# A change to a kernel

A Trainium2 kernel in raw Bass. Each change is traced through the code before it is run; then its result is given, and at the end why.

## The inputs

The reference program's inputs, by name, type and shape:

~~~text
x: float32 [10000, 512]
src: int32 [5000]
dst: int32 [5000]
edge_attr_64: float32 [5000, 64]
L0_gnn_W_e: float32 [64, 512]
L0_gnn_b_e: float32 [512]
L0_gnn_W1: float32 [512, 1024]
L0_gnn_b1: float32 [1024]
L0_gnn_g1: float32 [1024]
L0_gnn_beta1: float32 [1024]
L0_gnn_W2: float32 [1024, 512]
L0_gnn_b2: float32 [512]
L0_gnn_g2: float32 [512]
L0_gnn_beta2: float32 [512]
L0_gnn_eps: float32 []
L0_ffn_controller: float32 [512, 16, 4]
L0_ffn_f1: float32 [512, 16, 4, 32]
L0_ffn_f2: float32 [16, 4, 32, 512]
~~~

## The kernel

This version passes the check below. Parts that the changes do not touch are left out, as marked.

~~~python
import numpy as np
import concourse.bass as bass
from concourse import mybir
from contextlib import ExitStack
F32 = mybir.dt.float32
F32R = mybir.dt.float32r
I32 = mybir.dt.int32
ALU = mybir.AluOpType
ACT = mybir.ActivationFunctionType
AX = mybir.AxisListType
N, H = 10000, 512
E, ED = 5000, 64
P = 128
KH = H // P
F = 2 * H
KF = F // P
EPS = 1e-5
EP, ET = 125, 40
EW = 4
EN = ET // EW
# ... lines 21 to 26 left out
SUB = 4
RT = CW // SUB
GT = 16
NE, NS, FF = 16, 4, 32
ES = NE * NS
GB = P // GT
TB = 8
BW = TB * P
# ... lines 35 to 40 stand in the diff
    eng.wait_ge(*met)
    for sem, value in found:
        eng.wait_ge(sem, value)
def edge_aggregate(nc, sem, psum, ident, x, src, dst, edge_attr, W_e, b_e, agg, W1, w1, vectors, vec, w2):
    with ExitStack() as ctx:
        def sb(name, shape, dt=F32):
            return ctx.enter_context(nc.sbuf_tensor(name, shape, dt))
        zeros = sb("zeros", [P, ZC])
        web = sb("web", [ED + 1, H])
        before = sb("before", [P, EW * EP])
        trash, mhalf = sb("trash", [P, EW]), sb("mhalf_e", [P, EW])
        scol, dcol = sb("scol", [P, ET], I32), sb("dcol", [P, ET], I32)
        ea = sb("ea", [EP, ET, ED])
# ... lines 54 to 56 left out
        eaT = sb("eaT", [ED + 1, 2, EW * EP])
        xg = sb("xg", [P, XW * EW, H])
        st, mv = sb("est", [P, ET, 6]), sb("emv", [P, ET, 2])
        ve, rs, nb = sb("eve", [P, ET]), sb("ers", [P, ET]), sb("enb", [P, ET])
        sel = [[sb(f"sel{i}_{j}", [P, (j + 1) * EP], F32R) for j in range(EW)] for i in range(3)]
# ... lines 62 to 68 stand in the diff
        lds, ldd, lde = sem("src_loaded"), sem("dst_loaded"), sem("attr_loaded")
        gat = [sem(f"rows_gathered{i}") for i in range(XW)]
        sca = sem("rows_added")
        zr, dcf, drp, sl, ct = sem("zeros_ready"), sem("dstf"), sem("dst_row_psum"), sem("sel_ready"), sem("cnt_ready")
        aw, gn, ix = sem("away_ready"), sem("gone_ready"), sem("idx_ready")
        bst, bag, vpe, rst, nbr = sem("estats"), sem("emeanvar"), sem("evar_eps"), sem("erstd"), sem("emean_rstd")
        prr, msr, mhr, mlr = sem("pre_ready"), sem("msg_ready"), sem("msg_hi_ready"), sem("msg_lo_ready")
        tpr, etr, emr, cpr, cbr = sem("ea_transposed"), sem("eaT_ready"), sem("emb_ready"), sem("comb_psum"), sem("comb_ready")
# ... lines 77 to 84 left out
        with nc.Block() as block:
            @block.sync
            def _(sp):
                sp.wait_ge(const, 2)
                sp.dma_start(scol[0:EP, :], src.rearrange("(p i) -> p i", i=ET)).then_inc(lds, 16)
                sp.dma_start(dcol[0:EP, :], dst.rearrange("(p i) -> p i", i=ET)).then_inc(ldd, 16)
                attr = edge_attr.rearrange("(p i) d -> p i d", i=ET)
                for p0, p1 in ((0, EP // 16 * 16), (EP // 16 * 16, EP)):
                    sp.dma_start(ea[p0:p1, :, :], attr[p0:p1]).then_inc(lde, 16)
                sp.dma_start(web[0:ED, :], W_e).then_inc(wld, 16)
                sp.dma_start(web[ED:ED + 1, :], b_e.rearrange("(a n) -> a n", a=1)).then_inc(wld, 16)
# ... lines 96 to 106 left out
                sp.dma_start(vec["eps"][:, :], vectors["eps"].rearrange("(a n) -> a n", a=1).to_broadcast([P, 1]))\
                    .then_inc(vld, 16)
                sp.wait_ge(vld, 16 * len(vec))
                sp.wait_ge(sca, 16 * ET)
            @block.scalar
            def _(act):
                def attributes(w):
# ... lines 114 to 120 stand in the diff
                        act.wait_ge(prr, t + 1)
                        nc.scalar.activation(xg[0:EP, s, :], xg[0:EP, s, :], ACT.Relu, bias=nb[0:EP, t:t + 1]).then_inc(msr, 1)
                        act.wait_ge(msr, t + 1)
                        if w >= 2:
                            act.wait_ge(cpr, EW * (w - 1))
                        nc.scalar.activation(mhi[0:EP, t % (2 * EW), :], xg[0:EP, s, :], ACT.Copy).then_inc(mhr, 1)
                def collect(w):
                    if w >= 2:
# ... lines 129 to 135 stand in the diff
                    if w + 1 < EN:
                        attributes(w + 1)
                    if w >= 1:
                        collect(w - 1)
                    messages(w)
                collect(EN - 1)
            @block.gpsimd
            def _(pool):
                nc.gpsimd.memset(scol[:, :], 0).then_inc(const, 1)
                nc.gpsimd.iota(dcol[:, :].rearrange("p (w i) -> p w i", i=EW), pattern=[[0, EN], [P, EW]], base=N,
                               channel_multiplier=1).then_inc(const, 1)
                nc.gpsimd.memset(before[:, :], 1.0).then_inc(const, 1)
                pool.wait_ge(const, 3)
                nc.gpsimd.affine_select(out=before[:, :], in_=before[:, :], compare_op=ALU.is_gt, fill=0.0,
                                        base=(EW - 1) * EP, pattern=[[-1, EW * EP]], channel_multiplier=1).then_inc(const, 1)
# ... lines 151 to 154 left out
                nc.gpsimd.memset(eaT[ED:ED + 1, :, :], 1.0).then_inc(const, 1)
# ... lines 156 to 166 left out
                def root(w):
                    a, b = w * EW, (w + 1) * EW
                    pool.wait_ge(vpe, w + 1)
                    nc.gpsimd.tensor_tensor(rs[0:EP, a:b], ve[0:EP, a:b], mhalf[0:EP, :], ALU.pow).then_inc(rst, 1)
                def scatter(w):
# ... lines 172 to 174 left out
                    for t in window(w):
                        pool.wait_ge(cbr, t + 1)
                        nc.gpsimd.indirect_dma_start(
                            out=agg, out_offset=bass.IndirectOffsetOnAxis(ap=idx[:, t:t + 1], axis=0),
                            in_=comb[:, t % (2 * EW), :], in_offset=None, compute_op=ALU.add).then_inc(sca, 16)
# ... lines 180 to 193 left out
            def _(dve):
                nc.vector.memset(zeros[:, :], 0.0).then_inc(zr, 1)
                nc.vector.memset(comb[:, :, :], 0.0).then_inc(zr, 1)
# ... lines 197 to 201 left out
                def matches(w):
                    a, b = w * EW, (w + 1) * EW
                    dve.wait_ge(drp, w + 1)
                    if w >= 3:
                        dve.wait_ge(cpr, EW * (w - 2))
                    for t in window(w):
                        i = t % EW
                        nc.vector.tensor_scalar(sel[w % 3][i][0:EP, :], drow[0:EP, 0:(i + 1) * EP],
                                                dcolf[0:EP, t:t + 1], None, ALU.is_equal).then_inc(sl, 1)
                    nc.vector.tensor_tensor(away[:, a:b], trash[:, :], dcolf[:, a:b], ALU.subtract).then_inc(aw, 1)
                    for t in window(w):
                        i = t % EW
                        dve.wait_ge(sl, t + 1)
                        nc.vector.tensor_tensor_reduce(out=scr[i][0:EP, :], in0=sel[w % 3][i][0:EP, :].bitcast(F32),
                                                       in1=before[0:EP, (EW - 1 - i) * EP:EW * EP], scale=1.0, scalar=0.0,
                                                       op0=ALU.mult, op1=ALU.max, accum_out=cnt[0:EP, t:t + 1]).then_inc(ct, 1)
                    dve.wait_ge(aw, w + 1)
                    dve.wait_ge(ct, b)
                    nc.vector.tensor_tensor(gone[:, a:b], away[:, a:b], cnt[:, a:b], ALU.mult).then_inc(gn, 1)
                    dve.wait_ge(gn, w + 1)
                    nc.vector.tensor_tensor(idx[:, a:b], gone[:, a:b], dcolf[:, a:b], ALU.add).then_inc(ix, 1)
                def statistics(w):
                    a, b = w * EW, (w + 1) * EW
                    dve.wait_ge(gat[w % XW], 16 * EW * (w // XW + 1))
                    for t in window(w):
                        nc.vector.bn_stats(st[0:EP, t, :], xg[0:EP, slot(t), :]).then_inc(bst, 1)
                    for t in window(w):
                        dve.wait_ge(bst, t + 1)
                        nc.vector.bn_aggr(mv[0:EP, t, :], st[0:EP, t, :]).then_inc(bag, 1)
                    dve.wait_ge(bag, b)
                    nc.vector.tensor_scalar_add(ve[0:EP, a:b], mv[0:EP, a:b, 1], EPS).then_inc(vpe, 1)
                def combine(w):
                    a, b = w * EW, (w + 1) * EW
                    dve.wait_ge(rst, w + 1)
                    nc.vector.scalar_tensor_tensor(out=nb[0:EP, a:b], in0=mv[0:EP, a:b, 0], scalar=-1.0, in1=rs[0:EP, a:b],
                                                   op0=ALU.mult, op1=ALU.mult).then_inc(nbr, 1)
                    dve.wait_ge(nbr, w + 1)
# ... lines 239 to 245 stand in the diff
                    for t in window(w):
                        dve.wait_ge(mhr, t + 1)
# ... lines 248 to 262 stand in the diff
                dve.wait_ge(w1l, KH)
# ... lines 264 to 274 stand in the diff
                        pe.wait_ge(sl, EW * w)
                    for t in window(w):
                        j = t % EW
                        last = nc.tensor.transpose(drow[0:EP, j * EP:(j + 1) * EP], dcolf[0:EP, t:t + 1].to_broadcast([EP, EP]),
                                                   ident[0:EP, 0:EP])
                    last.then_inc(drp, 1)
                def embed(w):
# ... lines 282 to 302 stand in the diff
                spread(0)
                pe.wait_ge(lde, 32)
# ... lines 305 to 318 stand in the diff
    dve.wait_ge(hi_done, k + 1)
    nc_v.tensor_tensor(lo[:, k, :], whole[:, k, :], hi[:, k, :].bitcast(F32), ALU.subtract).then_inc(lo_done, 1)
def product(nc, out, w_hi, w_lo, a_hi, a_lo, chunks, m, ready=None):
    cols = slice(m * P, (m + 1) * P)
    for k in range(chunks):
# ... lines 324 to 327 left out
        last = nc.tensor.matmul(out, w_lo[:, k, cols], a_hi[:, k, :], start=False, stop=(k == chunks - 1))
    return last
def gnn_up(nc, sem, psum, ident, mhalf, x, agg, w1, vec, h1T, stats1, W2, w2):
    with ExitStack() as ctx:
        def sb(name, shape, dt=F32):
            return ctx.enter_context(nc.sbuf_tensor(name, shape, dt))
# ... lines 334 to 340 left out
        ve, rs, rse = sb("ve", [P, SUB]), sb("rs", [P, SUB]), sb("rse", [P, SUB])
# ... lines 342 to 344 left out
        tb, mb = psum[0:KH], psum[4:8]
# ... lines 346 to 357 left out
        def chunks(eng, body):
# ... lines 359 to 364 left out
        def static(c, least):
            return isinstance(c, int) and c < least
        with nc.Block() as block:
            @block.sync
            def _(sp):
                def load(c, b):
                    if not static(c, 2):
                        sp.wait_ge(hrd, (c - 1) * SUB)
                    for table, to, done in ((x, xt, ldx), (agg, at, lda)):
                        rows = table[span(c), :].rearrange("(j p) h -> p j h", p=RT)
                        for p0, p1 in ((0, RT // 16 * 16), (RT // 16 * 16, RT)):
                            sp.dma_start(to[b][p0:p1, :, :], rows[p0:p1]).then_inc(done[b], 16)
# ... lines 377 to 400 left out
            def _(pool):
                def root(c, b):
                    pool.wait_ge(vpe, c + 1)
                    nc.gpsimd.tensor_tensor(rs[0:RT, :], ve[0:RT, :], mhalf[0:RT, 0:SUB], ALU.pow).then_inc(rst, 1)
# ... lines 405 to 491 left out
            def _(pe):
                def turn(c, b):
                    if static(c, 1):
                        for j in range(SUB):
                            pe.wait_ge(hrd, j + 1)
                            for k in range(KH):
                                last = nc.tensor.transpose(tb[k][:, j * RT:(j + 1) * RT],
# ... lines 499 to 504 left out
                    for k in range(KH):
                        for j in range(SUB):
                            last = nc.tensor.transpose(tb[k][:, j * RT:(j + 1) * RT], ht[0:RT, j, k * P:(k + 1) * P],
# ... lines 508 to 535 left out
def gnn_down(nc, sem, psum, mhalf, h1T, vec, w2, h2T, stats1, stats2):
    with ExitStack() as ctx:
        def sb(name, shape, dt=F32):
            return ctx.enter_context(nc.sbuf_tensor(name, shape, dt))
        whi, wlo = w2["hi"], w2["lo"]
        b2c, gc, bc = vec["b2"], vec["g1"], vec["beta1"]
        mv, ve, rs = sb("mv1", [P, KF, 2]), sb("ve1", [P, KF]), sb("rs1", [P, KF])
# ... lines 543 to 558 left out
        def static(c, least):
            return isinstance(c, int) and c < least
        def chunks(eng, body):
# ... lines 562 to 568 left out
        with nc.Block() as block:
# ... lines 570 to 623 left out
            def _(act):
                act.wait_ge(nrm[5], 1)
                def nonlinear(c, b):
# ... lines 627 to 630 left out
                    for k in range(KF):
# ... lines 632 to 638 left out
                        nc.scalar.activation(ahi[b][:, k, :], aw[:, k, :], ACT.Copy).then_inc(hir, 1)
                def evict(c, b):
# ... lines 641 to 643 left out
                    for m in range(KH):
                        act.wait_ge(mmr, c * KH + m + 1)
                        nc.scalar.activation(h2o[b][:, m, :], psum[(4 * b + m)][:, 0:CW], ACT.Identity,
# ... lines 647 to 657 left out
            def _(pe):
                def multiply(c, b):
                    if not static(c, 1):
                        pe.wait_ge(lor, (c + 1) * KF)
                    for m in range(KH):
                        if not static(c, 2):
                            pe.wait_ge(evr, (c - 2) * KH + m + 1)
                        part = (lambda k: pe.wait_ge(lor, k + 1)) if static(c, 1) and m == 0 else None
                        product(nc, psum[4 * b + m][:, 0:CW], whi, wlo, ahi[b], alo[b], KF, m, part).then_inc(mmr, 1)
                chunks(pe, multiply)
def mixture(nc, sem, psum, ident, mhalf, x, h2T, x1d, vec, controller, f1, f2, out, stats2):
    with ExitStack() as ctx:
        def sb(name, shape, dt=F32):
            return ctx.enter_context(nc.sbuf_tensor(name, shape, dt))
        f1s = sb("f1s", [P, KH, ES * FF])
        f2s = sb("f2s", [P, NE, H])
        cts = sb("controller_s", [P, KH, 2 * ES])
        yT = sb("yT", [P, KH, ES, TB * GB])
        ibd = sb("inner_bd", [P, NE, TB, NS, GB])
# ... lines 677 to 684 left out
        ve, rs = sb("vex", [P, 1]), sb("rsx", [P, 1])
        xn = sb("xn2", [P, H])
        xhi = [sb(f"xn2_hi{i}", [P, H], F32R) for i in range(2)]
        xlo = [sb(f"xn2_lo{i}", [P, H], F32R) for i in range(2)]
# ... lines 689 to 695 stand in the diff
        x1b = [sb(f"x1_back{i}", [P, H]) for i in range(2)]
        rep = sb("rep", [P, QB * P], F32R)
        eye = sb("eye", [P, ES], F32R)
        repf = x1b[0]
# ... lines 700 to 707 stand in the diff
        cst, cstv = sem("ffn_const"), sem("ffn_const_v")
        ldh = [sem(f"h2_loaded{i}") for i in range(2)]
        ldx = [sem(f"x_loaded{i}") for i in range(2)]
        x1s = [sem(f"x1_stored{i}") for i in range(2)]
# ... lines 712 to 715 left out
        xnr, xhr, xlr, t2, xTr = sem("xn2_ready"), sem("xn2_hi_r"), sem("xn2_lo_r"), sem("xn2_transposed"), sem("xn2T_ready")
        pnr = sem("perm_new_ready")
        lgp, lgr, mxr, pTr = sem("logits_psum"), sem("logits_ready"), sem("max_ready"), sem("permT_ready")
        ptp, pbr, yp, yr = sem("perm_transposed"), sem("perm_bd_ready"), sem("y_psum"), sem("y_ready")
        inp, inv, ina = sem("inner_psum"), sem("inner_ready_v"), sem("inner_ready_a")
        rp, rr, ip, ihr, ilr = sem("r_psum"), sem("r_ready"), sem("inter_psum"), sem("inter_hi_r"), sem("inter_lo_r")
        fp, otr = sem("final_psum"), sem("out_ready")
        CONSTV = GT + 8
        def static(c, least):
            return isinstance(c, int) and c < least
        def row(k, j):
            if isinstance(k, int) and k * TB + j >= (NB - 1) * TB:
                return N - BW + (k - (NB - 1)) * BW + j * P
# ... lines 729 to 731 left out
        def blocks(eng, body):
            for k in range(NB + 1):
                body(k if k < NB else None, k - 1 if k > 0 else None)
        UNITS = TB * QB
        QE = NE // QB
        def exists(k, j):
            return k is not None and not (isinstance(k, int) and k == NB - 1 and j >= TB)
        def schedule(front, back):
            if front is not None and static(front, 1):
# ... lines 741 to 751 left out
            for m in range(TB):
                new, next_ = exists(front, m + 2), exists(front, m + 1)
                u = m * QB
                if front is not None:
                    yield "spread", m
                if back is not None and m == 0:
# ... lines 758 to 769 left out
                    yield "rows", m
                    yield "inner", 3
                    yield "unit", u + 2
                    yield "low", u + 2
                    if next_:
                        yield "logits", m + 1
# ... lines 776 to 783 stand in the diff
                    yield "unit", u + 1
                    yield "low", u + 1
                    yield "unit", u + 2
# ... lines 787 to 790 left out
                    yield "low", u + 3
                    if new:
                        yield "stats", m + 2
# ... lines 794 to 815 stand in the diff
                    yield "norm", m + 2
                if exists(front, m + 3 + (m + 1) % 2):
                    yield "silu", ((m + 4) // 2, (m % 2) * KH // 2, (m % 2 + 1) * KH // 2)
                if back is not None:
                    yield "final", m
                    yield "result", m
            if front is not None:
                yield "inner", 0
        def relu(op, q, s, *more):
            return op(ibd[32 * s:32 * s + 32, QE * q:QE * q + QE, :, s, :],
                      bD[q % 2][32 * s:32 * s + 32, 0:QE * TB * GB].rearrange("p (e j g) -> p e j g", e=QE, g=GB), *more)
        def unit_of(kb, u):
            return kb * UNITS + u
        def block_of(q, k, kb):
            return k if q == 0 else kb
        with nc.Block() as block:
            @block.sync
            def _(sp):
                def load_weights(i):
                    if i < KH:
                        sp.dma_start(f1s[:, i, :], f1[i * P:(i + 1) * P].rearrange("p e s f -> p (e s f)")).then_inc(wf1, 16)
                    elif i < KH + F2P:
                        es = slice((i - KH) * (NE // F2P), (i - KH + 1) * (NE // F2P))
# ... lines 839 to 864 left out
                def body(k, kb):
# ... lines 866 to 873 left out
                    if k is None:
                        for b in range(2):
                            sp.wait_ge(ots[b], 16 * (TB // 2) * (NB - 1))
# ... lines 877 to 890 left out
                for b in range(2):
                    sp.wait_ge(ots[b], 16 * (TB // 2) * NB)
            @block.gpsimd
            def _(pool):
# ... lines 895 to 897 left out
                nc.gpsimd.iota(pidx[:, :], pattern=[[0, 1]], base=0, channel_multiplier=1).then_inc(cst, 1)
# ... lines 899 to 903 left out
                pool.wait_ge(cstv, 1)
                nc.gpsimd.affine_select(out=repf[:, :], in_=repf[:, :], compare_op=ALU.is_ge, fill=0.0, base=0,
                                        pattern=[[1, QB * P]], channel_multiplier=-GB).then_inc(cst, 1)
                pool.wait_ge(cst, 5)
                nc.gpsimd.affine_select(out=repf[:, :], in_=repf[:, :], compare_op=ALU.is_ge, fill=0.0, base=GB - 1,
                                        pattern=[[-1, QB * P]], channel_multiplier=GB).then_inc(cst, 1)
                def root(k, j):
                    t = k * TB + j
                    pool.wait_ge(vpe, t + 1)
                    nc.gpsimd.tensor_tensor(rs[:, :], ve[:, :], mhalf[:, 0:1], ALU.pow).then_inc(rst, 1)
                def split(k, j):
                    t = k * TB + j
                    free = [] if static(t, 2) else [(yp, (t - 1) * KH)]
                    wait_apart(pool, (cst, 6), (xnr, t + 1), *free)
                    nc.gpsimd.tensor_copy(xhi[j % 2][:, :], xn[:, :]).then_inc(xhr, 1)
                    pool.wait_ge(xhr, t + 1)
                    nc.gpsimd.tensor_tensor(xlo[j % 2][:, :], xn[:, :], xhi[j % 2][:, :].bitcast(F32),
                                            ALU.subtract).then_inc(xlr, 1)
# ... lines 922 to 926 left out
                def body(k, kb):
                    for what, n in schedule(k, kb):
                        if what == "spread" and kb is None:
                            keep(k, n)
                        if what == "rows" and k is not None:
                            keep(k, n)
                        if what == "stats":
                            root(k, n)
                        if what == "norm":
# ... lines 936 to 938 left out
            def _(dve):
                norm_constants(nc, dve, None, gc, bc, stats2, mv2, ve2, rs2, sc, sh, nrm, KH, None)
                nc.vector.memset(repf[:, :], 1.0).then_inc(cstv, 1)
                for t in range(GT):
                    nc.vector.memset(tie[:, t:t + 1], float(np.linspace(0.0, 1e-6, GT, dtype=np.float32)[t])).then_inc(cstv, 1)
# ... lines 944 to 955 stand in the diff
                    t = k * TB + j
                    dve.wait_ge(t1, t + 1)
                    dve.wait_ge(ldx[j % 2], by2(t, j % 2, 16))
                    nc.vector.tensor_tensor(x1[j % 2][:, :], x1[j % 2][:, :], bA[:, :], ALU.add).then_inc(x1r, 1)
                def statistics(k, j):
                    t = k * TB + j
                    dve.wait_ge(x1r, t + 1)
                    nc.vector.bn_stats(st[:, :], x1[j % 2][:, :]).then_inc(bst, 1)
                    wait_apart(dve, (cstv, CONSTV), (bst, t + 1))
                    nc.vector.bn_aggr(mv[:, :], st[:, :]).then_inc(bag, 1)
                    dve.wait_ge(bag, t + 1)
                    nc.vector.tensor_scalar_add(ve[:, :], mv[:, 1:2], EPS).then_inc(vpe, 1)
                def normalize(k, j):
                    t = k * TB + j
                    dve.wait_ge(rst, t + 1)
                    if not static(t, 1):
                        dve.wait_ge(t2, t)
                        dve.wait_ge(xlr, t)
                    nc.vector.tensor_scalar(xn[:, :], x1[j % 2][:, :], mv[:, 0:1], rs[:, 0:1],
                                            ALU.subtract, ALU.mult).then_inc(xnr, 1)
                def select(k, j):
# ... lines 977 to 979 left out
                    nc.vector.tensor_tensor(lg3, bL.rearrange("p (g t) -> p g t", t=GT),
                                            tie[:, :].unsqueeze(1).to_broadcast([P, GB, GT]), ALU.add).then_inc(lgr, 1)
# ... lines 982 to 987 left out
                    nc.vector.tensor_tensor(pn[j % 2][:, :].rearrange("p (g t) -> p g t", t=GT), lg3,
                                            mx[:, :].unsqueeze(2).to_broadcast([P, GB, GT]), ALU.is_equal).then_inc(pnr, 1)
                def spread(k, j):
                    t = k * TB + j
# ... lines 992 to 999 stand in the diff
                    if not static(t, 1):
                        dve.wait_ge(fp, t * QB)
                    nc.vector.tensor_tensor(rbd[:, :, :], bA[:, :].rearrange("p (b t) -> p b t", t=P),
                                            mrt[:, :].unsqueeze(1).to_broadcast([P, QB, P]), ALU.mult).then_inc(rr, 1)
                def inter_low(kb, u):
                    q = unit_of(kb, u)
                    dve.wait_ge(ihr, q + 1)
                    if not static(q, QB):
                        dve.wait_ge(fp, q - QB + 1)
                    nc.vector.tensor_tensor(ilo[u % QB][:, :], bI[u % QB][:, :], ihi[u % QB][:, :].bitcast(F32),
                                            ALU.subtract).then_inc(ilr, 1)
                def result(kb, j):
                    t = kb * TB + j
                    dve.wait_ge(fp, (t + 1) * QB)
                    dve.wait_ge(ldb[j % 2], by2(t, j % 2, 16))
                    nc.vector.tensor_tensor(x1b[j % 2][:, :], bA[:, :], x1b[j % 2][:, :], ALU.add).then_inc(otr, 1)
                def body(k, kb):
                    for what, n in schedule(k, kb):
                        if what == "turn_g":
                            new_tile(k, n)
                        if what == "stats":
                            statistics(k, n)
                        if what == "norm":
                            normalize(k, n)
                        if what == "select":
                            select(k, n)
                        if what == "spread":
                            spread(k, n)
                        if what == "low":
                            inter_low(kb, n)
                        if what == "rows":
                            back_rows(kb, n)
                        if what == "result":
                            result(kb, n)
                        if what == "inner":
                            dve.wait_ge(inp, block_of(n, k, kb) * QB + n + 1)
                            for s in range(0, NS, 2):
                                relu(nc.vector.tensor_scalar_max, n, s, 0.0).then_inc(inv, 1)
                blocks(dve, body)
            @block.scalar
            def _(act):
                act.wait_ge(nrm[5], 1)
                def nonlinear(k, p, c0, c1):
                    pair = k * (TB // 2) + p
                    act.wait_ge(ldh[p % 2], by2(pair, p % 2, 16))
# ... lines 1045 to 1067 stand in the diff
                            if not static(q, QB):
                                act.wait_ge(fp, q - QB + 1)
                            nc.scalar.activation(ihi[n % QB][:, :], bI[n % QB][:, :], ACT.Copy).then_inc(ihr, 1)
                        if what == "turn_x":
# ... lines 1072 to 1075 left out
                            nc.scalar.activation(xT[:, :, :], bB[:, :].rearrange("p (k n) -> p k n", n=P),
                                                 ACT.Copy).then_inc(xTr, 1)
                        if what == "inner":
                            act.wait_ge(inp, block_of(n, k, kb) * QB + n + 1)
                            for s in range(1, NS, 2):
                                relu(nc.scalar.activation, n, s, ACT.Relu).then_inc(ina, 1)
                blocks(act, body)
            @block.tensor
            def _(pe):
                def turn_g(k, kb, j):
# ... lines 1086 to 1089 left out
                    if kb is not None and not (static(kb, 1) and j == 2):
                        pe.wait_ge(otr, kb * TB + j - 2)
                    for c in range(KH):
                        last = nc.tensor.transpose(bA[:, c * P:(c + 1) * P],
                                                   h2[(j // 2) % 2][:, c, (j % 2) * P:(j % 2 + 1) * P], ident[:, :])
                    last.then_inc(t1, 1)
                def turn_x(k, j):
                    t = k * TB + j
                    pe.wait_ge(xnr, t + 1)
                    if not static(t, 1):
                        pe.wait_ge(pbr, t)
                    for c in range(KH):
                        last = nc.tensor.transpose(bB[:, c * P:(c + 1) * P], xn[:, c * P:(c + 1) * P], ident[:, :])
                    last.then_inc(t2, 1)
                def logits(k, j):
                    t = k * TB + j
                    pe.wait_ge(xTr, t + 1)
                    if static(t, 1):
                        pe.wait_ge(wctl, 32)
                        pe.wait_ge(cstv, CONSTV)
                    for c in range(KH):
                        last = nc.tensor.matmul(bL, cts[:, c, :], xT[:, c, :], start=(c == 0), stop=(c == KH - 1))
                    last.then_inc(lgp, 1)
                def turn_p(k, j):
# ... lines 1114 to 1135 stand in the diff
                    if not static(kb * TB + j, 1):
                        pe.wait_ge(otr, kb * TB + j)
                    pe.wait_ge(pTr, kb * TB + j + 1)
                    for b in range(QB):
# ... lines 1140 to 1147 stand in the diff
                        pe.wait_ge(inv, (kb * QB + b + 1) * 2)
                        pe.wait_ge(ina, (kb * QB + b + 1) * 2)
                    if not static(q, QB):
                        pe.wait_ge(ilr, q - QB + 1)
                    for i in range(NS):
                        e = QE * b + i
                        last = nc.tensor.matmul(bI[b][32 * i:32 * i + 32, :],
                                                ibd[:, e, j, :, :].rearrange("p s g -> p (s g)"), f2s[:, e, :],
                                                start=True, stop=True)
                    last.then_inc(ip, 1)
                def final(kb, j):
                    pe.wait_ge(rr, kb * TB + j + 1)
                    for b in range(QB):
                        pe.wait_ge(ilr, unit_of(kb, j * QB + b) + 1)
                        nc.tensor.matmul(bA[:, :], rbd[:, b, :], ihi[b][:, :], start=(b == 0), stop=False)
                        nc.tensor.matmul(bA[:, :], rbd[:, b, :], ilo[b][:, :], start=False, stop=(b == QB - 1))\
                            .then_inc(fp, 1)
                def inner(k, q):
                    if q == 0:
                        if static(k, 1):
                            pe.wait_ge(wf1, 16 * KH)
                        pe.wait_ge(yr, (k + 1) * TB * KH)
                    else:
                        if q >= 2:
                            pe.wait_ge(inv, (k * QB + q - 1) * 2)
                            pe.wait_ge(ina, (k * QB + q - 1) * 2)
                    for e in range(QE * q, QE * q + QE):
                        for c in range(KH):
                            for s in range(NS):
                                es = e * NS + s
                                last = nc.tensor.matmul(
                                    bD[q % 2][32 * s:32 * s + 32, (e % QE) * 64:(e % QE) * 64 + 64],
                                    f1s[:, c, es * FF:(es + 1) * FF], yT[:, c, es, :],
                                    start=(c == 0), stop=(c == KH - 1))
                    last.then_inc(inp, 1)
                def body(k, kb):
                    for what, n in schedule(k, kb):
                        if what == "turn_g":
                            turn_g(k, kb, n)
                        if what == "turn_x":
                            turn_x(k, n)
                        if what == "logits":
# ... lines 1190 to 1203 stand in the diff
                            inner(block_of(n, k, kb), n)
                blocks(pe, body)
def gnn_mixture(nc, x, src, dst, edge_attr, W_e, b_e, W1, b1, g1, beta1, W2, b2, g2, beta2, eps,
                controller, f1, f2, out):
# ... lines 1208 to 1210 left out
    x1d = nc.dram_tensor("x1", [NB * BW, H], F32, kind="Internal").ap()
    with ExitStack() as ctx:
        psum = [ctx.enter_context(nc.psum_tensor(f"bank{i}", [P, 512], F32)) for i in range(8)]
        ident = ctx.enter_context(nc.sbuf_tensor("ident", [P, P], F32))
        mhalf = ctx.enter_context(nc.sbuf_tensor("mhalf", [P, KF], F32))
        stats2 = ctx.enter_context(nc.sbuf_tensor("stats2", [P, KH, NCH * 6], F32))
        def sem(name):
            return ctx.enter_context(nc.semaphore(name))
# ... lines 1219 to 1222 left out
        with nc.Block() as block:
            @block.gpsimd
            def _(pool):
                nc.gpsimd.memset(ident[:, :], 0.0).then_inc(identity, 1)
                pool.wait_ge(identity, 1)
                nc.gpsimd.affine_select(out=ident[:, :], in_=ident[:, :], compare_op=ALU.not_equal, fill=1.0,
# ... lines 1229 to 1235 left out
        with nc.sbuf_tensor("stats1", [P, KF, NCH * 6], F32) as stats1, ExitStack() as second:
            def split_buffers(ctx, name, chunks, width):
                return {part: ctx.enter_context(nc.sbuf_tensor(f"{name}_{part}", [P, chunks, width], F32R))
                        for part in ("hi", "lo")}
            w2 = split_buffers(second, "w2", KF, H)
            with ExitStack() as first:
# ... lines 1242 to 1245 left out
                edge_aggregate(nc, sem, psum, ident, x, src, dst, edge_attr, W_e, b_e, agg, W1, w1, vectors, vec, w2)
                gnn_up(nc, sem, psum, ident, mhalf, x, agg, w1, vec, h1T, stats1, W2, w2)
            gnn_down(nc, sem, psum, mhalf, h1T, vec, w2, h2T, stats1, stats2)
        mixture(nc, sem, psum, ident, mhalf, x, h2T, x1d, vec, controller, f1, f2, out, stats2)
# ... lines 1250 to 1267 left out
~~~

## The check

Each version is built for the chip and then run in the instruction-level simulator with its race detector on. The run must end, and the outputs must be finite and agree with the reference within bounds. A version can fail by a data race, a semaphore race, a deadlock, NaN or inf, wrong values, a read of memory that it has not written, or a refusal by the build. The simulator fills memory that was never written with NaN and refuses most reads of bytes that still belong to an earlier tile. The race detector takes semaphore waits and drains, with what follows from them, as order. Queue order serves between TensorE's matmuls and transposes, except in the row-tile case below; on another engine it does not order a compute instruction's write after an earlier compute instruction's read, whatever the distance. It also counts as data races, when nothing orders them, two engines on one PSUM bank and 32-partition quadrant, reads included; two matmuls from different row tiles of one tiling mode into one bank and quadrant; and two Pool instructions in which different Q7 cores both read or both write the same 16 partitions, the cores being counted from each operand's start partition. A wait on an engine's compute instruction covers its earlier compute instructions. Most reads of SBUF or PSUM bytes last written under another tensor's name are refused, padding included.

## Change 1, to the kernel above

~~~diff
--- before.py
+++ after.py
@@ -35,6 +35,8 @@
 NB = -(-N // BW)
 F2P = 4
 QB = ES // GT
+GH = GB // 2
+HP = P // 2
 UB = 3
 def wait_apart(eng, met, *waits):
     found = [(sem, value if isinstance(value, int) else eng.to_reg(value)) for sem, value in waits]
@@ -62,7 +64,7 @@
         scr = [sb(f"scr{j}", [P, (j + 1) * EP]) for j in range(EW)]
         comb = sb("comb", [P, 2 * EW, H])
         mhi, mlo = w2["hi"], w2["lo"]
-        tp, emb, drow, cps = psum[0:2], psum[2:4], psum[4], psum[5:8]
+        tp, drow, emb, cps = psum[0], psum[1], psum[2:6], psum[6:8]
         wld, const = sem("edge_w_loaded"), sem("edge_const")
         zeroed = [sem(f"zeroed{i}") for i in range(ZQ)]
         vld, w1ld, w1h, w1l = sem("vectors_loaded"), sem("w1_loaded"), sem("w1_hi_done"), sem("w1_lo_done")
@@ -114,7 +116,7 @@
                     act.wait_ge(tpr, w + 1)
                     if w >= 2:
                         act.wait_ge(emr, EW * (w - 1))
-                    nc.scalar.activation(eaT[0:ED, w % 2, :], tp[w % 2][0:ED, 0:EW * EP], ACT.Copy).then_inc(etr, 1)
+                    nc.scalar.activation(eaT[0:ED, w % 2, :], tp[0:ED, 0:EW * EP], ACT.Copy).then_inc(etr, 1)
                 def messages(w):
                     for t in window(w):
                         s = slot(t)
@@ -129,7 +131,7 @@
                         act.wait_ge(sca, 16 * EW * (w - 1))
                     for t in window(w):
                         act.wait_ge(cpr, t + 1)
-                        nc.scalar.activation(comb[0:EP, t % (2 * EW), :], cps[t % 3][0:EP, :], ACT.Copy).then_inc(cbr, 1)
+                        nc.scalar.activation(comb[0:EP, t % (2 * EW), :], cps[t % 2][0:EP, :], ACT.Copy).then_inc(cbr, 1)
                 act.wait_ge(const, CONST)
                 attributes(0)
                 for w in range(EN):
@@ -239,7 +241,7 @@
                     for t in window(w):
                         dve.wait_ge(emr, t + 1)
                         nc.vector.scalar_tensor_tensor(out=xg[0:EP, slot(t), :], in0=xg[0:EP, slot(t), :],
-                                                       scalar=rs[0:EP, t:t + 1], in1=emb[t % 2][0:EP, :],
+                                                       scalar=rs[0:EP, t:t + 1], in1=emb[t % EW][0:EP, :],
                                                        op0=ALU.mult, op1=ALU.add).then_inc(prr, 1)
                     if w >= 2:
                         dve.wait_ge(cpr, EW * (w - 1))
@@ -248,15 +250,17 @@
                         nc.vector.tensor_tensor(mlo[0:EP, t % (2 * EW), :], xg[0:EP, slot(t), :],
                                                 mhi[0:EP, t % (2 * EW), :].bitcast(F32), ALU.subtract).then_inc(mlr, 1)
                 matches(0)
+                matches(1)
                 statistics(0)
                 statistics(1)
-                statistics(2)
                 for w in range(EN):
-                    if w + 1 < EN:
-                        matches(w + 1)
                     combine(w)
+                    if w == 0:
+                        statistics(2)
                     if w + 3 < EN:
                         statistics(w + 3)
+                    if w + 2 < EN:
+                        matches(w + 2)
                 dve.wait_ge(w1ld, 16)
                 for k in range(KH):
                     split_weight(nc.vector, w1["whole"], w1["hi"], w1["lo"], w1h, w1l, k)
@@ -264,11 +268,11 @@
             @block.tensor
             def _(pe):
                 def turn(w):
-                    if w >= 2:
-                        pe.wait_ge(etr, w - 1)
+                    if w >= 1:
+                        pe.wait_ge(etr, w)
                     for t in window(w):
                         j = t % EW
-                        last = nc.tensor.transpose(tp[w % 2][0:ED, j * EP:(j + 1) * EP], ea[:, t, :], ident[0:EP, 0:EP])
+                        last = nc.tensor.transpose(tp[0:ED, j * EP:(j + 1) * EP], ea[:, t, :], ident[0:EP, 0:EP])
                     last.then_inc(tpr, 1)
                 def spread(w):
                     if w >= 1:
@@ -282,21 +286,21 @@
                     pe.wait_ge(etr, w + 1)
                     for t in window(w):
                         j = t % EW
-                        if t >= 2:
-                            pe.wait_ge(prr, t - 1)
-                        nc.tensor.matmul(emb[t % 2][0:EP, :], eaT[:, w % 2, j * EP:(j + 1) * EP], web[:, :],
+                        if t >= EW:
+                            pe.wait_ge(prr, t - EW + 1)
+                        nc.tensor.matmul(emb[t % EW][0:EP, :], eaT[:, w % 2, j * EP:(j + 1) * EP], web[:, :],
                                          start=True, stop=True).then_inc(emr, 1)
                 def add_up(w):
                     pe.wait_ge(mlr, EW * (w + 1))
                     for t in window(w):
                         j = t % EW
-                        if t >= 3:
-                            pe.wait_ge(cbr, t - 2)
+                        if t >= 2:
+                            pe.wait_ge(cbr, t - 1)
                         for i in range(j, EW):
                             s = (w % 2) * EW + i
                             pick = sel[w % 3][i][0:EP, j * EP:(j + 1) * EP]
-                            nc.tensor.matmul(cps[t % 3][0:EP, :], pick, mhi[0:EP, s, :], start=(i == j), stop=False)
-                            last = nc.tensor.matmul(cps[t % 3][0:EP, :], pick, mlo[0:EP, s, :], start=False,
+                            nc.tensor.matmul(cps[t % 2][0:EP, :], pick, mhi[0:EP, s, :], start=(i == j), stop=False)
+                            last = nc.tensor.matmul(cps[t % 2][0:EP, :], pick, mlo[0:EP, s, :], start=False,
                                                     stop=(i == EW - 1))
                         last.then_inc(cpr, 1)
                 pe.wait_ge(dcf, 1)
@@ -305,14 +309,13 @@
                 turn(0)
                 pe.wait_ge(wld, 32)
                 pe.wait_ge(const, CONST)
+                embed(0)
                 for w in range(EN):
                     if w + 1 < EN:
                         spread(w + 1)
                         turn(w + 1)
-                    if w >= 1:
-                        add_up(w - 1)
-                    embed(w)
-                add_up(EN - 1)
+                        embed(w + 1)
+                    add_up(w)
 def split_weight(dve, whole, hi, lo, hi_done, lo_done, k):
     nc_v = dve
     nc_v.tensor_copy(hi[:, k, :], whole[:, k, :]).then_inc(hi_done, 1)
@@ -689,7 +692,7 @@
         xT = sb("xn2_T", [P, KH, P])
         lg, mx = sb("logits", [P, P]), sb("logits_max", [P, GB])
         tie = sb("tie", [P, GT])
-        pbd = sb("perm_bd", [P, ES, GB], F32R)
+        pbd = sb("perm_bd", [P, ES, GH], F32R)
         rbd = sb("back_bd", [P, QB, P], F32R)
         ihi = [sb(f"inter_hi{i}", [P, H], F32R) for i in range(QB)]
         ilo = [sb(f"inter_lo{i}", [P, H], F32R) for i in range(QB)]
@@ -700,8 +703,9 @@
         pidx, pq = sb("pidx", [P, 1], I32), sb("pq", [P, 2], I32)
         pqf = sb("pqf", [P, 2])
         gid, tgid = sb("gid", [P, GB]), x1b[1][:, 0:P]
-        mtg, mrt = sb("mask_token_group", [P, GB]), sb("mask_row_token", [P, P])
+        mtg, mrt = sb("mask_token_group", [P, GH]), sb("mask_row_token", [P, P])
         bA, bB, bD, bI = psum[0], psum[1], psum[2:4], psum[4:8]
+        bY = [bD, bI[0:2]]
         bL, bP = bB[:, 0:P], bB[:, 0:ES]
         wctl, wf1, wf2 = sem("controller_loaded"), sem("f1_loaded"), sem("f2_loaded")
         nrm = [sem(n) for n in ("h2_agg", "h2_var_eps", "h2_rstd", "scale2_ready", "mean_scaled2", "shift2_ready")]
@@ -776,8 +780,7 @@
                     yield "unit", u + 3
                     yield "low", u + 3
                     if front is not None:
-                        yield "sum_a", m
-                        yield "sum_b", m
+                        yield "sums", m
                 elif back is not None:
                     yield "unit", u
                     yield "low", u
@@ -794,22 +797,19 @@
                     if next_:
                         yield "turn_x", m + 1
                     if front is not None:
-                        yield "sum_a", m
+                        yield "sums", m
                     yield "rows", m
                     if next_:
                         yield "logits", m + 1
-                    if front is not None:
-                        yield "sum_b", m
                 else:
                     if new:
                         yield "turn_g", m + 2
                         yield "stats", m + 2
                     if next_:
                         yield "turn_x", m + 1
-                    yield "sum_a", m
+                    yield "sums", m
                     if next_:
                         yield "logits", m + 1
-                    yield "sum_b", m
                 if next_:
                     yield "select", m + 1
                 if new:
@@ -944,12 +944,12 @@
                 nc.vector.tensor_copy(eye[:, :], ident[:, 0:ES]).then_inc(cstv, 1)
                 dve.wait_ge(cst, 6)
                 nc.vector.tensor_copy(rep[:, :], repf[:, :]).then_inc(cstv, 1)
-                nc.vector.tensor_scalar(pq[:, 0:1], pidx[:, :], 4, None, ALU.logical_shift_right).then_inc(cstv, 1)
+                nc.vector.tensor_scalar(pq[:, 0:1], pidx[:, :], 4, GH - 1, ALU.logical_shift_right, ALU.bitwise_and).then_inc(cstv, 1)
                 nc.vector.tensor_scalar(pq[:, 1:2], pidx[:, :], GB - 1, None, ALU.bitwise_and).then_inc(cstv, 1)
                 dve.wait_ge(cstv, GT + 5)
                 nc.vector.tensor_copy(pqf[:, :], pq[:, :]).then_inc(cstv, 1)
                 dve.wait_ge(cstv, GT + 6)
-                nc.vector.tensor_scalar(mtg[:, :], gid[:, :], pqf[:, 0:1], None, ALU.is_equal).then_inc(cstv, 1)
+                nc.vector.tensor_scalar(mtg[:, :], gid[:, 0:GH], pqf[:, 0:1], None, ALU.is_equal).then_inc(cstv, 1)
                 nc.vector.tensor_scalar(mrt[:, :], tgid[:, :], pqf[:, 1:2], None, ALU.is_equal).then_inc(cstv, 1)
                 dve.wait_ge(cstv, CONSTV)
                 def new_tile(k, j):
@@ -992,8 +992,8 @@
                     dve.wait_ge(ptp, t + 1)
                     if not static(t, 1):
                         dve.wait_ge(yp, t * KH)
-                    nc.vector.tensor_tensor(pbd[:, :, :], bP.unsqueeze(2).to_broadcast([P, ES, GB]),
-                                            mtg[:, :].unsqueeze(1).to_broadcast([P, ES, GB]), ALU.mult).then_inc(pbr, 1)
+                    nc.vector.tensor_tensor(pbd[:, :, :], bP.unsqueeze(2).to_broadcast([P, ES, GH]),
+                                            mtg[:, :].unsqueeze(1).to_broadcast([P, ES, GH]), ALU.mult).then_inc(pbr, 1)
                 def back_rows(kb, j):
                     t = kb * TB + j
                     dve.wait_ge(rp, t + 1)
@@ -1045,23 +1045,21 @@
                     for c in range(c0, c1):
                         nc.scalar.activation(h2[p % 2][:, c, :], h2[p % 2][:, c, :], ACT.Silu, bias=sh[:, c:c + 1],
                                              scale=sc[:, c:c + 1]).then_inc(gr, 1)
-                def to_yT(k, j, c):
-                    t = k * TB + j
-                    act.wait_ge(yp, t * KH + c + 1)
-                    nc.scalar.activation(yT[:, c, :, j * GB:(j + 1) * GB],
-                                         bD[c % 2][:, :].rearrange("p (e g) -> p e g", g=GB), ACT.Copy).then_inc(yr, 1)
+                def to_yT(k, j, c, r):
+                    t = k * TB + j
+                    act.wait_ge(yp, t * KH + c + r + 1)
+                    nc.scalar.activation(yT[:, c:c + 2, :, j * GB + r * GH:j * GB + (r + 1) * GH],
+                                         bY[c // 2][r][:, :].rearrange("p (c e g) -> p c e g", c=2, g=GH), ACT.Copy).then_inc(yr, 1)
                 def body(k, kb):
                     for what, n in schedule(k, kb):
                         if what == "silu":
                             nonlinear(k, *n)
-                        if what == "sum_a":
+                        if what == "sums":
                             if n == 0 and not static(k, 1):
                                 act.wait_ge(inp, k * QB)
-                            to_yT(k, n, 0)
-                            to_yT(k, n, 1)
-                        if what == "sum_b":
-                            to_yT(k, n, 2)
-                            to_yT(k, n, 3)
+                            for c in range(0, KH, 2):
+                                for r in range(2):
+                                    to_yT(k, n, c, r)
                         if what == "unit":
                             q = unit_of(kb, n)
                             act.wait_ge(ip, q + 1)
@@ -1114,22 +1112,29 @@
                     t = k * TB + j
                     pe.wait_ge(pnr, t + 1)
                     nc.tensor.matmul(bP, pn[j % 2][:, :], eye[:, :], start=True, stop=True).then_inc(ptp, 1)
-                def sums(k, j, chunks):
-                    t = k * TB + j
-                    if chunks[0] == 0:
-                        pe.wait_ge(pbr, t + 1)
-                        pe.wait_ge(xlr, t + 1)
-                        if j == 0 and not static(k, 1):
-                            pe.wait_ge(inv, k * QB * 2)
-                            pe.wait_ge(ina, k * QB * 2)
-                    for c in chunks:
-                        q = t * KH + c
-                        if not static(q, 2):
-                            pe.wait_ge(yr, q - 1)
-                        o = bD[c % 2][:, :]
-                        r = pbd[:, :, :].rearrange("p e g -> p (e g)")
-                        nc.tensor.matmul(o, xhi[j % 2][:, c * P:(c + 1) * P], r, start=True, stop=False)
-                        nc.tensor.matmul(o, xlo[j % 2][:, c * P:(c + 1) * P], r, start=False, stop=True).then_inc(yp, 1)
+                def sums(k, kb, j):
+                    t = k * TB + j
+                    pe.wait_ge(pbr, t + 1)
+                    pe.wait_ge(xlr, t + 1)
+                    if j == 0 and not static(k, 1):
+                        pe.wait_ge(inv, k * QB * 2)
+                        pe.wait_ge(ina, k * QB * 2)
+                    if not static(t, 1):
+                        pe.wait_ge(yr, t * KH)
+                    for h in range(2):
+                        if h and kb is not None:
+                            pe.wait_ge(ilr, unit_of(kb, j * QB + 1) + 1)
+                        done = {}
+                        for c in (2 * h, 2 * h + 1):
+                            for part in (xhi, xlo):
+                                for r in range(2):
+                                    rows = slice(r * HP, (r + 1) * HP)
+                                    done[r] = nc.tensor.matmul(
+                                        bY[h][r][:, (c % 2) * HP * GH:(c % 2 + 1) * HP * GH],
+                                        part[j % 2][rows, c * P:(c + 1) * P],
+                                        pbd[rows, :, :].rearrange("p e g -> p (e g)"), start=part is xhi, stop=part is xlo)
+                        for r in range(2):
+                            done[r].then_inc(yp, 1)
                 def rows(k, kb, j):
                     if exists(k, j + 2):
                         pe.wait_ge(x1r, k * TB + j + 3)
@@ -1140,8 +1145,10 @@
                         last = nc.tensor.matmul(bA[:, b * P:(b + 1) * P], rep[:, b * P:(b + 1) * P], pT[:, j, :],
                                                 start=True, stop=True)
                     last.then_inc(rp, 1)
-                def inter(kb, u):
+                def inter(k, kb, u):
                     j, b, q = u // QB, u % QB, unit_of(kb, u)
+                    if b < 2:
+                        pe.wait_ge(yr, (k * TB + j if k is not None else NB * TB) * KH)
                     if static(kb, 1) and u == 0:
                         pe.wait_ge(wf2, 16 * F2P)
                     if j == 0:
@@ -1190,14 +1197,12 @@
                             logits(k, n)
                         if what == "spread":
                             turn_p(k, n)
-                        if what == "sum_a":
-                            sums(k, n, (0, 1))
-                        if what == "sum_b":
-                            sums(k, n, (2, 3))
+                        if what == "sums":
+                            sums(k, kb, n)
                         if what == "rows":
                             rows(k, kb, n)
                         if what == "unit":
-                            inter(kb, n)
+                            inter(k, kb, n)
                         if what == "final":
                             final(kb, n)
                         if what == "inner":
~~~

### Trace

1. The hunks, in order.
- Constants: GH = 4, HP = 64 are new.
- Edge PSUM: tp is bank 0, drow bank 1, emb banks 2-5, cps banks 6-7 (was three banks).
- ACT `attributes` reads the single `tp`; `collect` reads `cps[t % 2]`.
- DVE `combine` reads `emb[t % EW]`; the DVE order becomes matches(0), matches(1), statistics(0), statistics(1), then per w: combine(w), statistics, matches(w+2).
- PE `turn` waits `etr >= w`; `embed` waits `prr >= t - 3`; `add_up` waits `cbr >= t - 1` from t = 2. PE order: embed(0), then per w spread(w+1), turn(w+1), embed(w+1), add_up(w).
- Mixture: `pbd` and `mtg` shrink to GH groups, and `bY = [bD, bI[0:2]]` adds banks 4-5 to the sums.
- Schedule: "sum_a"/"sum_b" become "sums".
- Constants `pq`, `mtg`; `spread`'s broadcast; ACT `to_yT(k, j, c, r)`; PE `sums` in two row tiles; `inter` waits `yr` for b < 2.

2. Edge banks. tp 0, drow 1, emb 2-5, cps 6-7 are eight disjoint banks. tp is [0:64, 0:500] and drow [0:125, 0:500], each within 512 fp32 columns. No bank is shared.

3. Is tp reused safely? turn(1) waits `etr >= 1`, the copy made by attributes(0); turn(2) waits 2. The ACT read is finished before each rewrite. eaT is still double: attributes(2) waits `emr >= 4`, so embed(0) has read eaT slot 0. Closed by those two waits.

4. emb reuse: t = 4 waits `prr >= 1`, t = 39 waits `prr >= 36`, in each case the DVE read of tile t-4. Bank t % 4 matches on both sides. Closed.

5. DVE order against `spread`. matches(1) needs `drp >= 2`. spread(1) waits `sl >= 4` from matches(0), and comes after embed(0) in PE order. embed(0) waits `etr >= 1`, which comes from attributes(0) with tpr = 1. No DVE item past matches(0) is needed, so matches(1) clears. For matches(3), `cpr >= 4` means add_up(0) is done, the right user of sel[0].

6. Does the new PE order agree with ACT's unchanged order? ACT runs:
   `attributes(0)`; w = 0: attributes(1), messages(0); w = 1: attributes(2), collect(0), messages(1).
   PE runs: spread(0), turn(0), embed(0); w = 0: spread(1), turn(1), embed(1), add_up(0); w = 1: spread(2), turn(2), embed(2), add_up(1).
   The first trip goes as follows.
- turn(0) gives tpr = 1, attributes(0) gives etr = 1, embed(0) gives emr = 4.
- turn(1) passes `etr >= 1` and gives tpr = 2. attributes(1) gives etr = 2.
- combine(0) on DVE raises prr to 4; embed(1) needs prr 1 to 4 for t = 4 to 7 and passes. messages(0) raises mhr to 4, and combine(0) raises mlr to 4.
- add_up(0) passes `mlr >= 4`. t = 0 and t = 1 have no cbr wait and give cpr = 2. t = 2 executes `pe.wait_ge(cbr, t - 1)`, that is cbr >= 1.

7. Who raises cbr to 1? Only `collect`, whose line ends in `.then_inc(cbr, 1)`. The first call is collect(0), in ACT's iteration w = 1, after attributes(2). attributes(2) starts with `act.wait_ge(tpr, w + 1)`, that is tpr >= 3. tpr gets one increment per turn, from `last.then_inc(tpr, 1)`, so 3 needs turn(2). turn(2) is in PE iteration w = 1, behind add_up(0), where PE stands. PE waits on cbr, ACT waits on tpr, and neither can move.

8. Did the old order have the same cycle? There PE iteration 1 ran turn(2) before add_up(0), so tpr = 3 came first, attributes(2) ran, and collect(0) drained cps while add_up(0) proceeded. The move of add_up ahead of the next turn removes that lead. Two cps banks cannot hold the four tiles of a window, so the wait at t = 2 is inside the first window. Timing cannot avoid it: each engine stream is in program order for its waits.

9. Can DVE break the cycle? After combine(0) it runs statistics(2) and statistics(3), then matches(2), which waits `drp >= 3` from spread(2), also behind add_up(0). DVE stops there as well. It writes neither cbr nor tpr.

10. Mixture sums, values. mtg compares gid's first 4 columns with (p >> 4) & 3. Rows 0-63 give groups 0-3 in bank r = 0; rows 64-127 give groups 4-7 in bank r = 1. Each c takes 64 * 4 = 256 columns, so two fill 512. The ACT view (c e g) with c = 2, g = 4 leaves e = 64 and goes to columns j*8 + r*4. The layout agrees, provided the unprinted gid fill is 0..7.

11. Row tiles and bits. For h = 0, r = 0 uses bank 2 and r = 1 bank 3; for h = 1, banks 4 and 5. The two row tiles never share a bank. `start` for the second c clears the bank's bits only after the first c's lo matmul on the same bank, so its sum is complete. The PSUM page of the Trainium skill says such a clear leaves the data alone.

12. yp rises 4 per tile: h0r0, h0r1, h1r0, h1r1; ACT waits c + r + 1 = 1, 2, 3, 4. The TensorE page of the Trainium skill says matmuls complete in program order, across tiles of the array too, so each count names its bank.

13. Banks 4-5 shared with `inter`. sums(j) at h = 1 waits ilr for unit 4j+1, issued earlier in the same m; that DVE subtraction follows ihr, so both readers are past. inter(j, b < 2) waits `yr >= (k*TB + j)*KH`, all sums before tile j evacuated; with k None the value is 80 * 4 = 320. For block 0, kb is None and no inter has run. Units u and u+1 of m = 0 are in left-out lines, so that placement is not checked. The printed branches order well.

14. The mixture part shows no fault in the printed lines, but the run never reaches it. The deciding fault is in edge_aggregate and certain on every schedule: PE at add_up(0), t = 2, needs cbr >= 1; ACT at attributes(2) needs tpr >= 3; each is behind the other. No race or bad read was found before that point. The forecast is a deadlock in the first window of edges.

Verdict before the run: it deadlocks (chance of passing: 3 in 100).

### Result

The version deadlocked.

~~~text
DeadlockException: Deadlock detected!
simulate(): machine quiescent with 45 timeline(s) still parked — deadlock:
  core 0 I-1421: parked on SemWait { wait: SyncWait { sync_type: semaphore, id: 139, ant_name: Some("comb_ready"), wait_mode: sem_ge_imm, wait_value: Some(1), wait_reg: None }, receive_overhead_ns: 29 }
  core 0 I-163: parked on SemWait { wait: SyncWait { sync_type: semaphore, id: 135, ant_name: Some("ea_transposed"), wait_mode: sem_ge_imm, wait_value: Some(3), wait_reg: None }, receive_overhead_ns: 4 }
  core 0 I-1805: parked on SemWait { wait: SyncWait { sync_type: semaphore, id: 117, ant_name: Some("rows_added"), wait_mode: sem_ge_imm, wa
~~~

## Trying a fix

Step 7 found it: `comb_ready` parked at 1 is PE in add_up(0), and `ea_transposed` parked at 3 is ACT in attributes(2). The cut third entry, `rows_added`, follows. `collect(w - 1)` must precede `attributes(w + 1)`; this keeps the change's PE order and two cps banks.

~~~diff
--- before.py
+++ after.py
@@ -136,8 +136,8 @@
                 attributes(0)
                 for w in range(EN):
+                    if w >= 1:
+                        collect(w - 1)
                     if w + 1 < EN:
                         attributes(w + 1)
-                    if w >= 1:
-                        collect(w - 1)
                     messages(w)
                 collect(EN - 1)
~~~

After messages(0), collect(0) needs only cpr from add_up(0) and frees both banks in turn, so PE reaches turn(2) before attributes(2) asks for tpr 3. Later windows repeat this order. From w = 2 collect waits for scatter(w - 2), whose messages are already combined. Counts and space stay the same. The left-out Pool order and the unrun mixture, with its row tiles and shared banks, are the remaining risk; a pass is likely. Chance of passing: 82 in 100.

The patched version passed the check.

The pass confirms that the new ACT order ends the deadlock, in the simulator and not on a chip. The patch cures the fault. Against the passing kernel, the patched version no longer has `attributes(w + 1)` running while `collect(w - 1)` waits for sums, but the change's PE order had already ruled that out. "must precede" is too strong: PE could instead call `turn(w + 2)` before `add_up(w)`. Nor need PE reach `turn(2)` "before `attributes(2)` asks": ACT may ask first and wait. The Pool order was guessed at.

## Why change 1 failed

The rule comes from the code: each engine passes its own waits in program order, so two engines that each wait for a call behind the other's wait can never move. In the passing kernel PE called `turn(w + 1)` before `add_up(w - 1)`, which kept the transposes ahead of the sums.

A chip would hang too: the hang page of the Trainium skill lists unsatisfiable semaphore waits as a cause, and these are independent of timing.

The trace in hindsight. The forecast was right, and by the real cause. Step 7 decided it, with the call orders of step 6.

Step 9 says DVE reaches `matches(2)`; that rests on left-out gather lines behind `statistics(3)`, and the cycle does not need it. Step 10 rests on the unprinted `gid` fill, and step 13 on left-out schedule lines. The patched version keeps the mixture changes, so its pass settles the doubts of steps 10 and 13 for the simulator's check, with nothing added about a chip. The trace named no second fault, and the run of the patched version showed none.

To carry over. When a change moves a consumer ahead of the next producer call on one engine, write out the other engine's call order too, and check that the call freeing each buffer does not stand behind a wait for that later producer.
